# A change to a kernel

A Trainium2 kernel in raw Bass. Each change is traced through the code before it is run; then its result is given, and at the end why.

## The inputs

The reference program's inputs, by name, type and shape:

~~~text
x: float32 [2, 256, 256]
ctx_1024: float32 [2, 4096, 256]
mask_1x1xSxS2_bk1: bool [1, 1, 256, 4096]
L0_xattn_w_q: float32 [256, 256]
L0_xattn_b_q: float32 [256]
L0_xattn_w_k: float32 [256, 256]
L0_xattn_b_k: float32 [256]
L0_xattn_w_v: float32 [256, 256]
L0_xattn_b_v: float32 [256]
L0_xattn_w_o: float32 [256, 256]
L0_xattn_b_o: float32 [256]
L0_attn_Wq: float32 [256, 256]
L0_attn_Wk: float32 [256, 256]
L0_attn_Wv: float32 [512, 256]
L0_attn_Wg: float32 [512, 256]
L0_attn_Wo: float32 [256, 512]
L0_attn_gnorm_w: float32 [128]
L0_ffn_gate_w: float32 [256, 8]
L0_ffn_gate_b: float32 [8]
L0_ffn_expert_w: float32 [8, 256, 256]
L0_ffn_expert_b: float32 [8, 256]
~~~

## The kernel

This version passes the check below. Parts that the changes do not touch are left out, as marked.

~~~python
from contextlib import ExitStack, contextmanager
import numpy as np
import concourse.bass as bass
from concourse import mybir
F32 = mybir.dt.float32
BF16 = mybir.dt.bfloat16
I32 = mybir.dt.int32
F32R = mybir.dt.float32r
U8 = mybir.dt.uint8
U16 = mybir.dt.uint16
ALU = mybir.AluOpType
ACT = mybir.ActivationFunctionType
AXX = mybir.AxisListType.X
AXXY = mybir.AxisListType.XY
P = 128
NB = 2
NQ = 256
D = 256
# ... lines 19 to 21 left out
QT = NQ // P
TT = NB * QT
KIN = D // P
KB = 7
CH = KB * P
HC = CH // 2
G = 4
# ... lines 29 to 31 left out
PADV = 32
# ... lines 33 to 40 left out
MROW = NPROD * DK
COLS = 32
KROWS = MROW + 4
# ... lines 44 to 49 left out
NE = 8
# ... lines 51 to 85 left out
    GENERAL_RING += [("m", m) for m in TILES_AT[n_]]
A0, QB, S0, OB, XB = 0, 2, 4, 6, 7
XN_BANKS = (XB, S0)
XB_USES = [("rows", 0)]
for n_ in range(NU):
    XB_USES += [("out", OUT_AT[n_])] if n_ in OUT_AT else []
    XB_USES += [("rows", ROWS_AT[n_])] if n_ in ROWS_AT else []
XB_USES += [("out", STAGES - 1)]
XB_AT = {what: n for n, what in enumerate(XB_USES)}
# ... lines 95 to 104 stand in the diff
       "prob_ready": 2 * NU, "prob_used": NU, "outT_ready": STAGES, "out_turned": STAGES, "scaled": STAGES,
       "combined": STAGES, "hide_ready": 1, "pad_taken": 1, "masks_loaded": 32, "ctx_loaded0": 16, "ctx_loaded1": 16,
       "mrows_loaded0": 8 * STAGES, "mrows_loaded1": 8 * STAGES,
       "k_stacked0": 96, "k_stacked1": 96, "k_stacked2": 96, "k_stacked3": 96,
       "dve_chain": DVE_CHAIN}
LOOP_ONLY = ("diff_ready", "alpha_ready", "scaled", "hide_ready", "pad_taken", "masks_loaded")
TURNS = [("at", 0), ("at", 1), ("n2", 0), ("n2", 1), ("at", 2), ("at", 3), ("qk", 0), ("n2", 2), ("qk", 1),
         ("n2", 3), ("qk", 2), ("qk", 3), ("y", 0), ("y", 1), ("n3", 0), ("n3", 1),
         ("y", 2), ("y", 3), ("w", 0), ("n3", 2), ("n3", 3), ("w", 2)]
# ... lines 114 to 117 left out
TB, SIDE = 0, 2
AT_BANKS = (0, 1, 5, 6)
TWO_BANKS = 6
def turn_bank(kind, t):
    n = TURN_AT[kind, t]
    return OTHER_BANK.get((kind, t), TB) if n >= TWO_BANKS else n % 2
def side_bank(kind, t):
    return {("ro", 1): RET_BANKS[0], ("ro", 3): RET_BANKS[3]}.get((kind, t), SIDE)
PAIR_BANKS = (5, 6, 1, 7)
LONE = 4
RET_BANKS = (1, 7, 3, 4)
OTHER_BANK = {("y", 1): RET_BANKS[1], ("n3", 1): RET_BANKS[1], ("y", 3): RET_BANKS[2], ("n3", 3): RET_BANKS[2]}
def ret_place(t, h):
    first = (t % QT * 2 + h % 2) * RDV
    return RET_BANKS[t // QT * 2 + h // 2], slice(first, first + RDV)
class Chunk:
    def __init__(self, sems, it, loop):
        self.sems, self.it, self.loop = sems, it, loop
# ... lines 136 to 165 left out
def build(nc, a):
    with ExitStack() as ctx:
        place = {}
        def sb(name, shape, dt=F32):
            place[name] = nc.sbuf_base
            return ctx.enter_context(nc.sbuf_tensor(name, shape, dt))
# ... lines 172 to 178 left out
        x_in = sb("x_in", [P, TT, D])
        xbo = sb("xbo", [P, TT, D])
        xn = sb("xn", [P, TT, D])
        xnT = sb("xnT", [P, KIN, TT * P])
        wq = sb("wq", [P, KIN, D])
        wk = sb("wk", [P, KIN, D])
        wv = sb("wv", [P, KIN, D])
        wo = sb("wo", [P, KIN, D])
        bq = sb("bq", [P, KIN])
        bq4 = sb("bq4", [P, KIN])
        bk = sb("bk", [P, KIN])
        bv = sb("bv", [P, KIN])
        bo_row = sb("bo_row", [P, D])
        w_late = sb("w_late", [P, KIN * (2 * D + 2 * NV) + (NV // P) * D])
        gn = sb("gn", [P, 1])
        rope = sb("rope", [P, 2, QT, RDK // 2])
# ... lines 195 to 201 stand in the diff
        signs = sb("signs", [P, 2], BF16)
        minus = sb("minus", [P, 1])
        limit = sb("limit", [1, 1])
        early_sums = sb("early_sums", [P, 3])
        odd_row = sb("odd_row", [1, 512])
        any_odd = sb("any_odd", [1, 1])
        flags = sb("flags", [P, NBLK])
        wnd = sb("wnd", [1, 12, NCH])
        first_of = sb("first_of", [1, NCH])
# ... lines 211 to 218 left out
        x1 = mask_room[:, 0:TT * D].rearrange("p (t c) -> p t c", t=TT)
        x2 = mask_room[:, TT * D:2 * TT * D].rearrange("p (t c) -> p t c", t=TT)
# ... lines 221 to 239 left out
        mpart = sb("mpart", [P, 2, QT, 4, G], BF16)
        mrows = sb("mrows", [4 * G, 2, NQ], BF16)
        acc = sb("acc", [P, STAGES, TILES, E1])
        rsum = sb("rsum", [P, STAGES, TILES])
        stats = sb("stats", [P, TT, 6])
        moments = sb("moments", [P, TT, 2])
        glog = sb("glog", [P, TT, NE])
        gexp = sb("gexp", [P, TT, NE])
        nwts = sb("nwts", [P, TT, NE])
# ... lines 249 to 255 stand in the diff
        kpart_room = kpart[:, :, :, :].rearrange("p f c k -> p (f c k)")
        qparts = [room[:, 0:3 * TT * P // 2].bitcast(BF16).rearrange("p (c t) -> p c t", c=3)
                  for room in (xbo[:, :, :].rearrange("p t c -> p (t c)"), acc[:, :, :, :].rearrange("p s i e -> p (s i e)"))]
        q_rest = prob[:, :, :].rearrange("p a b -> p (a b)")[:, (PROBS - 2) * 2 * NQ:].rearrange("p (n q) -> p n q", n=NB * KIN)
        w_ret = w_late[:, 0:KIN * (2 * D + 2 * NV)].rearrange("p (c n) -> p c n", c=KIN)
        w_reto = w_late[:, KIN * (2 * D + 2 * NV):].rearrange("p (c n) -> p c n", c=NV // P)
        half = NKEY // 4
        sums = w_late[:, 0:half].bitcast(U16)
        sums2 = w_late[:, half:half + half // 2].bitcast(U16)
# ... lines 265 to 273 left out
        w_exp = [ctx_room[:, 0:NE * D].rearrange("p (e n) -> p e n", e=NE),
                 kpart_room[:, 0:2 * NE * D].bitcast(F32).rearrange("p (e n) -> p e n", e=NE)]
        ret_cols = KIN * (2 * D + 2 * NV)
        ret_high = sb_over("kstack", 0, "ret_high", [P, KIN, 2 * D + 2 * NV])
        ret_low = sb_over("w_late", 0, "ret_low", [P, KIN, 2 * D + 2 * NV])
        exp_high = sb_over("kstack", 4 * ret_cols, "exp_high", [P, KIN, NE, D])
        exp_low = [sb_over(of, 0, f"exp_low_{of}", [P, NE, D]) for of in ("ctxT", "kpart")]
        gate_parts = sb("gate_parts", [P, KIN, 2, NE], F32R)
# ... lines 282 to 296 left out
        at_tok = late2[:, 0:TT * D].rearrange("p (t c) -> p t c", t=TT)
        y_tok = late2[:, 1024:1024 + TT * NV].rearrange("p (t c) -> p t c", t=TT)
        bank = ctx.enter_context(nc.psum_tensor("bank", [P, 8, 512], F32))
        xbank_b = bank[:, XB, :].bitcast(BF16)
        names = """rows_of_one rows_begun rows_copied x_loaded x_second index_loaded wk_loaded wq_loaded wv_loaded w_loaded wo_loaded late_loaded const_ready ident_ready ones_ready
# ... lines 302 to 305 left out
            sq_ready y_ready var_ready root_ready side_ready side_taken neg_max exp_ready w_ready pair_ready pair_read
            dve_post out_written settled windows_added ret_loaded experts_loaded split high_taken""".split()
# ... lines 308 to 310 left out
        only = Chunk({n: sem(n) for n in [*(n for n in PER if n not in LOOP_ONLY), *("first_k_" + n for n in ("hi", "taken", "mid", "cut"))]}, 0, False)
# ... lines 312 to 326 left out
        def _(sp):
            def load_x(b, loaded):
                tiles = slice(QT * b, QT * b + QT)
# ... lines 330 to 334 left out
            load_ctx(0, slice(0, HC), s["ctx_half"])
            load_x(0, s["x_loaded"])
            load_ctx(0, slice(HC, CH), only["ctx_loaded0"])
# ... lines 338 to 347 left out
            def stack_edges(n, loaded):
                b, f = divmod(n, KIN)
                sp.dma_start(kstack[MROW:KROWS, b, f * HF:(f + 1) * HF, :], edge[:, :].unsqueeze(1).to_broadcast([KROWS - MROW, HF, CH])
# ... lines 351 to 360 left out
            def load_rows(c, st):
                b, g = divmod(st, NG)
                sp.wait_ge(*c.at("mrows_ready", st + 1))
                sp.dma_start(qstack[MROW:KROWS, G * g:G * g + G, b, :], mrows[:, st % 2, :]).then_inc(c[f"mrows_loaded{st % 2}"], 16)
            def late_weights():
                sp.dma_start(w_ret[:, :, :], a["w_ret"].rearrange("(c p) n -> p c n", p=P)).then_inc(s["ret_loaded"], 16)
                sp.dma_start(w_reto[:, :, :], a["w_reto"].rearrange("(c p) n -> p c n", p=P)).then_inc(s["late_loaded"], 16)
            def late_constants():
                sp.dma_start(bo_row[:, :], a["bo"].rearrange("(a n) -> a n", a=1).to_broadcast([P, D])).then_inc(s["w_loaded"], 16)
# ... lines 370 to 376 stand in the diff
                sp.dma_start(gb_row[:, :], a["gb"].rearrange("(a n) -> a n", a=1).to_broadcast([P, NE])).then_inc(s["late_loaded"], 16)
            def late_experts():
                sp.dma_start(w_exp[0], a["w_exp"][:, 0:P, :].rearrange("e p n -> p e n")).then_inc(s["experts_loaded"], 16)
                sp.dma_start(w_exp[1], a["w_exp"][:, P:2 * P, :].rearrange("e p n -> p e n")).then_inc(s["experts_loaded"], 16)
            def write_out():
                for t in range(TT):
                    sp.wait_ge(s["pair_read"], NE * (t + 1))
                    sp.wait_ge(s["side_taken"], SIDE_AT["bias", t // QT] + 1)
                    sp.dma_start(a["out"][t * P:(t + 1) * P, :], x_in[:, t, :]).then_inc(s["out_written"], 16)
# ... lines 386 to 398 left out
            load_ctx(1, slice(0, CH), only["ctx_loaded1"])
# ... lines 400 to 457 left out
        def _(pool):
# ... lines 459 to 468 left out
            pool.memset(edge[0:1, :], 0.0).then_inc(s["edge_ready"], 1)
            pool.wait_ge(s["edge_ready"], 2)
            pool.memset(kstack[MROW:KROWS, 0, 0:HF, :].rearrange("r h k -> r (h k)").bitcast(F32), TWO_ONES).then_inc(s["ones_ready"], 1)
            pool.wait_ge(s["ones_ready"], 1)
            def root(n, width, first=0):
                pool.wait_ge(s["var_ready"], n + 1)
                some = slice(first, first + width)
                pool.tensor_tensor(nw[:, 3, some], nw[:, 0, some], halves[:, 0:width], ALU.pow).then_inc(s["root_ready"], 1)
            def late_roots():
# ... lines 478 to 483 stand in the diff
            root(1, QT)
            pool.wait_ge(s["xn_ready"], TT)
            def scan():
                for t in range(QT):
                    pool.wait_ge(mask_loaded[t], 16)
                pool.tensor_copy(shown_late[:, :, :], mask_all[:, :, (FIRST + 1) * P:NKEY]).then_inc(s["odd_ready"], 1)
                pool.tensor_copy(hidden_early[:, :], mask_all[:, 1, EARLY // 2:EARLY]).then_inc(s["odd_ready"], 1)
            def keys_cut(c, n):
                f = n % KIN
# ... lines 493 to 504 left out
                pool.tensor_tensor(full, full, kpart[:, f, 0, :], ALU.subtract).then_inc(c["k_rest"], 1)
# ... lines 506 to 512 left out
                pool.tensor_tensor(kpart[:, f, 2, :], full, kpart[:, f, 1, :], ALU.subtract).then_inc(c["k_cut"], 1)
            def queries_cut(n):
# ... lines 515 to 519 left out
                pool.tensor_tensor(full, full, part[:, 0, :], ALU.subtract).then_inc(s["q_rest_mid"], 1)
# ... lines 521 to 523 left out
                pool.tensor_tensor(part[:, 2, :], full, part[:, 1, :], ALU.subtract).then_inc(s["q_cut"], 1)
# ... lines 525 to 536 left out
            def hide_all(c):
# ... lines 538 to 542 left out
                for kt in range(KB):
                    keys = slice(kt * P, (kt + 1) * P)
                    if kt < W0_OWN:
                        pool.tensor_scalar(hide_q[:, :, keys], mask_q[:, :, keys], HIDDEN, None, ALU.mult)
                        ins = pool.tensor_scalar(hide_k[:, kt, :], mask_k[:, kt, :], HIDDEN, None, ALU.mult)
                    else:
                        pool.tensor_scalar(hide_q[:, :, keys], mask_q[:, :, keys], pad[:, 0:1], HIDDEN, ALU.add, ALU.mult)
                        ins = pool.tensor_scalar(hide_k[:, kt, :], mask_k[:, kt, :], pad[:, 0:1], HIDDEN, ALU.add, ALU.mult)
# ... lines 551 to 559 left out
            def split_late(after):
                pool.wait_ge(s["ret_loaded"], 16)
                pool.tensor_copy(ret_high[:, :, :], w_ret[:, :, :]).then_inc(s["split"], 1)
                pool.wait_ge(s["split"], 1)
                def ret_rest(c):
                    pool.tensor_tensor(ret_low[:, c, :], w_ret[:, c, :], ret_high[:, c, :].bitcast(F32), ALU.subtract).then_inc(s["split"], 1)
                def exp_whole(c):
                    pool.tensor_copy(exp_high[:, c, :, :], w_exp[c]).then_inc(s["split"], 1)
                    pool.wait_ge(s["split"], SPLIT_EXPERT[c])
                def exp_rest(c, i):
                    some = slice(i * NE // 2, (i + 1) * NE // 2)
                    pool.tensor_tensor(exp_low[c][:, some, :], w_exp[c][:, some, :], exp_high[:, c, some, :].bitcast(F32), ALU.subtract
                                       ).then_inc(s["split"], 1)
# ... lines 573 to 575 left out
                pool.wait_ge(s["late_loaded"], 16 * LATE_LOADS)
                pool.tensor_copy(gate_parts[:, :, 0, :], w_gate[:, :, :]).then_inc(s["split"], 1)
                pool.wait_ge(s["split"], SPLIT_RET + 1)
                pool.tensor_tensor(gate_parts[:, :, 1, :], w_gate[:, :, :], gate_parts[:, :, 0, :].bitcast(F32), ALU.subtract).then_inc(s["split"], 1)
                pool.wait_ge(s["experts_loaded"], 32)
                exp_whole(0)
                exp_rest(0, 0)
                after(1)
                exp_rest(0, 1)
                exp_whole(1)
# ... lines 586 to 591 stand in the diff
                else:
                    pool.wait_ge(s["at_ready"], QT)
            with pool.If(fast > 0):
                pool.wait_ge(s["q_cut"], 3)
                pool.wait_ge(*only.at("max_cut", 2))
                keys_cut(only, 2)
                pool.wait_ge(*only.at("max_cut", 3))
                keys_cut(only, 3)
                pool.wait_ge(*only.at("max_cut", 4))
                stream_and_bias()
# ... lines 602 to 604 left out
            with pool.If(fast < 1):
# ... lines 606 to 613 left out
                with each_window(pool, count) as c:
# ... lines 615 to 617 left out
                    for st in range(STAGES):
                        pool.wait_ge(*c.at("alpha_ready", st + 1))
                        settle(pool)
                        pool.tensor_tensor(acc[:, st, :, :], acc[:, st, :, :],
                                           alpha[:, st % 4, :].unsqueeze(2).to_broadcast([P, TILES, E1]), ALU.mult).then_inc(c["scaled"], 1)
# ... lines 623 to 627 left out
        def _(pe):
# ... lines 629 to 633 left out
            def turn_first(b):
# ... lines 635 to 638 left out
                for t in range(QT):
                    pe.wait_ge(s["xn_ready"], QT * b + t + 1)
                    for f in range(KIN):
                        mm = pe.transpose(bank[:, XN_BANKS[b], f * NQ + t * P:f * NQ + (t + 1) * P], xn[:, QT * b + t, f * P:(f + 1) * P], ident[:, :])
                mm.then_inc(s["xnT_ready"], 1)
            def queries(n):
# ... lines 645 to 649 left out
                for i in range(KIN):
                    mm = pe.matmul(out, wq[:, i, f * P:(f + 1) * P], xnT[:, i, b * NQ:(b + 1) * NQ], start=(i == 0), stop=(i == KIN - 1),
                                   skip_group_check=True)
                mm.then_inc(s["q_ready"], 1)
# ... lines 654 to 666 left out
            def keys_half(c, n, h, rows=range(KIN)):
# ... lines 668 to 674 left out
                for i in rows:
                    mm = pe.matmul(bank[:, c.key_banks(n) + h, 0:HC], wk[:, i, f * P:(f + 1) * P], ctxT[:, b, i, h * HC:(h + 1) * HC],
                                   start=(i == 0), stop=(i == KIN - 1), skip_group_check=True)
                if KIN - 1 in rows:
                    mm.then_inc(c["k_ready"], 1)
# ... lines 680 to 684 left out
            def value_blocks(c, b, blocks, out):
                for k in blocks:
                    for i in range(KIN):
                        mm = pe.matmul(out[:, (k - blocks[0]) * D:(k - blocks[0] + 1) * D], ctxT[:, b, i, k * P:(k + 1) * P], wv[:, i, :],
                                       start=(i == 0), stop=(i == KIN - 1))
                mm.then_inc(c["v_ready"], 1)
# ... lines 691 to 699 left out
            def max_tile(c, m):
# ... lines 701 to 720 left out
                for half_ in range(2):
                    out = bank[:, pair + half_, 0:HC]
                    if not c.loop:
                        for j4 in range(0, P, COLS):
                            mm = pe.matmul(out[j4:j4 + COLS, :], qstack[0:MROW + 1, h, b, qt * P + j4:qt * P + j4 + COLS],
                                           kstack[0:MROW + 1, b, h, half_ * HC:(half_ + 1) * HC], start=True, stop=True,
                                           tile_position=(0, j4), skip_group_check=True)
                    else:
                        pe.matmul(out, qstack[0:MROW + 1, h, b, qt * P:(qt + 1) * P], kstack[0:MROW + 1, b, h, half_ * HC:(half_ + 1) * HC],
                                  start=True, stop=False, skip_group_check=True)
                        mm = pe.matmul(out, identb[:, :], hide_q[:, qt, half_ * HC:(half_ + 1) * HC], start=False, stop=True, skip_group_check=True)
                mm.then_inc(c["max_ready"], 1)
# ... lines 733 to 739 left out
            def turn_rows(c, st):
                pe.wait_ge(*c.at("max_cut", st + 1))
                take_last_bank(c, "rows", st)
                for qt in range(QT):
                    mm = pe.transpose(xbank_b[0:4 * G, qt * P:(qt + 1) * P],
                                      mpart[:, st % 2, qt, :, :].rearrange("p c h -> p (c h)"), identb[:, :])
                mm.then_inc(c["rows_turned"], 1)
            def first_rows():
# ... lines 748 to 751 left out
                for half_, where in enumerate((XB, OB)):
                    for hh in range(2):
                        for qt in range(QT):
                            mm = pe.matmul(bank[MROW:KROWS, where, hh * NQ + qt * P:hh * NQ + (qt + 1) * P],
                                           mpart[:, 0, qt, :, 2 * half_ + hh], identb[:, :], start=True, stop=True,
                                           tile_position=(0, MROW), skip_group_check=True)
                    mm.then_inc(only["rows_turned"] if half_ else s["rows_begun"], 1)
            def straight_rows(st):
                pe.wait_ge(*only.at("max_cut", st + 1))
                take_last_bank(only, "rows", st)
                for j in range(G):
                    for qt in range(QT):
                        mm = pe.transpose(xbank_b[MROW:KROWS, j * NQ + qt * P:j * NQ + (qt + 1) * P], mpart[:, st % 2, qt, :, j], identb[:, :],
                                          tile_position=(0, MROW))
                mm.then_inc(only["rows_turned"], 1)
            def turn_outputs(c, st):
                pe.wait_ge(*c.at("outT_ready", st + 1))
                take_last_bank(c, "out", st)
                for qt in range(QT):
                    mm = pe.transpose(bank[:, XB, qt * P:(qt + 1) * P], outT[:, st % 2, qt * P:(qt + 1) * P], ident[:, :])
                mm.then_inc(c["out_turned"], 1)
            def scores(c, u, jj):
# ... lines 774 to 787 left out
                for hh in range(2):
                    h = G * g + 2 * jj + hh
                    if not c.loop:
                        for j4 in range(0, P, COLS):
                            mm = pe.matmul(out[j4:j4 + COLS, hh * NQ:(hh + 1) * NQ], kstack[0:KROWS, b, h, kt * P + j4:kt * P + j4 + COLS],
                                           qstack[0:KROWS, h, b, :], start=True, stop=True, tile_position=(0, j4), skip_group_check=True)
                        continue
                    pe.matmul(out[:, hh * NQ:(hh + 1) * NQ], kstack[0:KROWS, b, h, kt * P:(kt + 1) * P], qstack[0:KROWS, h, b, :],
                              start=(hh == 0), stop=False, skip_group_check=True)
                if c.loop:
                    mm = pe.matmul(out, identb[:, :], hide_k[:, kt, :].unsqueeze(1).to_broadcast([P, 2, NQ]),
                                   start=False, stop=True, skip_group_check=True)
                mm.then_inc(c["score_ready"], 1)
            def weighted(c, u):
# ... lines 802 to 806 left out
                for j in range(G):
                    e = (G * g + j) * E1
                    mm = pe.matmul(bank[32 * j:32 * j + PADV, OB, 0:NQ], vals[:, b, kt, e:e + PADV],
                                   prob[:, (2 * u + j // 2) % PROBS, (j % 2) * NQ:(j % 2 + 1) * NQ], start=(kt == 0), stop=(kt == KB - 1),
                                   tile_position=(0, 32 * j), skip_group_check=True)
                mm.then_inc(c["prob_used"], 1)
# ... lines 813 to 847 left out
            def turn(kind, t, out, src, blocks, width=P):
                assert TURNS[len(turns)] == (kind, t)
                before = len(turns) - 1 if len(turns) < TWO_BANKS or (kind, t) in OTHER_BANK else len(turns)
                if before > 0:
                    pe.wait_ge(s["turn_taken"], before)
                for f in range(blocks):
                    mm = pe.transpose(out[:, f * P:(f + 1) * P], src[:, f * width:(f + 1) * width], ident[:, :])
                mm.then_inc(s["turned"], 1)
                turns.append((kind, t))
# ... lines 857 to 864 left out
            def attention_out(t):
                pe.wait_ge(s["wo_loaded"], 32)
                taken("at", t)
                for c in range(KIN):
                    mm = pe.matmul(bank[:, AT_BANKS[t], 0:D], xnT[:, c, t * P:(t + 1) * P], wo[:, c, :], start=(c == 0), stop=(c == KIN - 1))
                mm.then_inc(s["o_ready"], 1)
            def turn_at(t):
                pe.wait_ge(s["at_ready"], t + 1)
                turn("at", t, bank[:, turn_bank("at", t), :], at_tok[:, t, :], KIN)
            def turn_xn(kind, t):
                pe.wait_ge(s[kind + "_ready"], t + 1)
                turn(kind, t, bank[:, turn_bank(kind, t), :], xn[:, t, :], KIN)
            def project_ret(t, m, halves=(0, 1)):
# ... lines 878 to 880 left out
                cols = slice(m * 512, (m + 1) * 512)
# ... lines 882 to 885 left out
                for c in halves:
                    mm = pe.matmul(bank[:, 2 + m, :], xn_low[:, c, t * P:(t + 1) * P], ret_high[:, c, cols], start=False, stop=(c == KIN - 1))
                if KIN - 1 in halves:
                    mm.then_inc(s["proj_ready"], 1)
            def turn_first_half():
                pe.wait_ge(s["late_loaded"], 16 * LATE_LOADS)
                pe.wait_ge(s["split"], SPLIT_RET)
# ... lines 893 to 907 left out
            def tail_of_all(c):
                def turn_qk(t):
                    pe.wait_ge(s["rope_ready"], t + 1)
                    turn("qk", t, bank[:, TB, :], qk_rot[:, t % 2, :], 4)
# ... lines 912 to 948 left out
                def ret_values(r):
# ... lines 950 to 954 left out
                    cols = slice(h * RDV, (h + 1) * RDV)
# ... lines 956 to 958 left out
                    pe.matmul(early, w[:, 0:P], v_tok[:, 2 * b, cols], start=True, stop=True, skip_group_check=True)
                    pe.matmul(late_, w[:, P:2 * P], v_tok[:, 2 * b, cols], start=True, stop=False, skip_group_check=True)
                    pe.matmul(late_, w[:, 2 * P:3 * P], v_tok[:, 2 * b + 1, cols],
                              start=False, stop=True, skip_group_check=True).then_inc(s["ret_ready"], 1)
# ... lines 963 to 973 left out
                def retention_out(t):
# ... lines 975 to 977 left out
                    for c in range(4):
                        mm = pe.matmul(out[:, 0:D], yT[:, c, t * P:(t + 1) * P], w_reto[:, c, :], start=(c == 0), stop=(c == 3))
                    mm.then_inc(s["side_ready"], 1)
                def turn_y(t):
                    pe.wait_ge(s["y_ready"], RH * QT * (t // QT) + (RH if t % QT == 0 else RH * QT) + (RH // 2 if t % QT == 0 else 0))
                    turn("y", t, bank[:, turn_bank("y", t), :], y_tok[:, t, :], 4)
                def logits(t):
                    pe.wait_ge(s["split"], SPLIT_ALL)
                    taken("n3", t)
                    out = side("logit", t)
                    for c in range(KIN):
                        both = gate_parts[:, c, :, :].rearrange("p i e -> p (i e)")
                        for i, part in enumerate((xn_high, xn_low)):
                            mm = pe.matmul(out[:, 0:2 * NE], part[:, c, t * P:(t + 1) * P], both, start=(c == i == 0), stop=(c == i == KIN - 1))
                    mm.then_inc(s["side_ready"], 1)
                def split_product(out, t, c, experts):
                    high, low = xn_high[:, c, t * P:(t + 1) * P], xn_low[:, c, t * P:(t + 1) * P]
                    pe.matmul(out, high, exp_high[:, c, experts, :], start=(c == 0), stop=False, skip_group_check=True)
                    pe.matmul(out, high, exp_low[c][:, experts, :], start=False, stop=False, skip_group_check=True)
                    return pe.matmul(out, low, exp_high[:, c, experts, :], start=False, stop=(c == KIN - 1), skip_group_check=True)
                def pair(t, pr, halves=(0, 1)):
                    m = t * (NE // 2) + pr
                    if m >= len(PAIR_BANKS) and 0 in halves:
                        pe.wait_ge(s["pair_read"], 2 * (m - len(PAIR_BANKS) + 1))
                    for c in halves:
                        mm = split_product(bank[:, PAIR_BANKS[m % 4], :], t, c, slice(2 * pr, 2 * pr + 2))
                    if KIN - 1 in halves:
                        mm.then_inc(s["pair_ready"], 1)
                def last_four():
                    for i in range(LONE):
                        m = (TT * NE - LONE) // 2 + i
                        pe.wait_ge(s["pair_read"], 2 * (m - len(PAIR_BANKS) + 1))
                        for c in range(KIN):
                            mm = split_product(bank[:, PAIR_BANKS[m % 4], 0:D], TT - 1, c, slice(NE - LONE + i, NE - LONE + i + 1))
# ... lines 1012 to 1023 stand in the diff
                ret_scores(RH + 1)
                turn_y(1)
                retention_out(0)
                retention_out(1)
                ret_values(RH)
                ret_scores(RH + 2)
                ret_scores(RH + 3)
                ret_values(RH + 1)
                ret_values(RH + 2)
# ... lines 1033 to 1065 left out
            def odd_late():
# ... lines 1067 to 1069 left out
                for i in range(2 * LATE // ODD_LATE):
                    pe.matmul(bank[0:1, OB, 0:ODD_LATE], signs[:, 0:1], shown[:, i * ODD_LATE:(i + 1) * ODD_LATE],
                              start=(i == 0), stop=(i == 2 * LATE // ODD_LATE - 1), skip_group_check=True)
            def odd_early():
                pe.wait_ge(s["odd_ready"], 2)
                for i in range(EARLY // 2 // ODD_EARLY):
                    pe.matmul(bank[0:1, OB, ODD_LATE:ODD_ALL], signs[:, 1:2], hidden_early[:, i * ODD_EARLY:(i + 1) * ODD_EARLY],
                              start=(i == 0), stop=(i == EARLY // 2 // ODD_EARLY - 1), skip_group_check=True)
            def odd_sums():
                pe.wait_ge(s["early_summed"], 2)
                pe.wait_ge(s["uneven"], 1)
                pe.matmul(bank[0:1, OB, ODD_ALL:ODD_SUMS], minus[:, :], early_sums[:, :], start=True, stop=True,
                          skip_group_check=True).then_inc(s["odd_summed"], 1)
# ... lines 1083 to 1152 left out
        def _(act):
# ... lines 1154 to 1161 left out
            def first_row():
# ... lines 1163 to 1167 left out
                act.dma_start(kstack[MROW:MROW + 1, 0, 0:HF, :], edge[0:1, :].unsqueeze(1).to_broadcast([1, HF, CH])).then_inc(only["k_stacked0"], 16)
# ... lines 1169 to 1202 left out
            def values_out(c, n):
# ... lines 1204 to 1210 left out
                act.copy(vals[:, b, blocks[0]:blocks[0] + nk, 0:NH * E1].rearrange("p k (h e) -> p k h e", e=E1)[:, :, :, 0:DK],
                         src[:, 0:nk * D].rearrange("p (k h d) -> p k h d", k=nk, h=NH)).then_inc(c["v_evac"], 1)
# ... lines 1213 to 1266 left out
            def take_turn(kind, t, out, src, **how):
                assert TURNS[len(takes)] == (kind, t)
                act.wait_ge(s["turned"], len(takes) + 1)
                act.activation(out, src, ACT.Identity if "bias" in how else ACT.Copy, **how).then_inc(s["turn_taken"], 1)
                takes.append((kind, t))
            def take_xn(kind, t):
                assert TURNS[len(takes)] == (kind, t)
                act.wait_ge(s["turned"], len(takes) + 1)
                act.copy(xn_high[:, :, t * P:(t + 1) * P], bank[:, turn_bank(kind, t), 0:D].rearrange("p (f q) -> p f q", f=KIN)
                         ).then_inc(s["high_taken"], 1)
                takes.append((kind, t))
            def take_at(t):
                act.wait_ge(s["turned"], TURN_AT["at", t] + 1)
                act.activation(xnT[:, 0, t * P:(t + 1) * P], bank[:, turn_bank("at", t), 0:P], ACT.Identity, bias=bv[:, 0:1])
                take_turn("at", t, xnT[:, 1, t * P:(t + 1) * P], bank[:, turn_bank("at", t), P:2 * P], bias=bv[:, 1:2])
            def tail_of_all():
# ... lines 1283 to 1290 left out
                def take_qk(t):
                    take_turn("qk", t, qkT[:, :, t * P:(t + 1) * P], bank[:, TB, :].rearrange("p (f q) -> p f q", f=4))
# ... lines 1293 to 1295 left out
                        act.wait_ge(s["sq_ready"], QT * (2 * two + 2))
                    for t in range(QT * b, QT * b + QT):
                        for h in range(2 * two, 2 * two + 2):
                            where, cols = ret_place(t, h)
                            act.activation(squares[:, t % 2, h * RDV:(h + 1) * RDV], bank[:, where, cols],
                                           ACT.Square, accum_out=sumsq[:, t, h:h + 1]).then_inc(s["sq_ready"], 1)
                def take_y(t):
                    take_turn("y", t, yT[:, :, t * P:(t + 1) * P], bank[:, turn_bank("y", t), :].rearrange("p (f q) -> p f q", f=4), scale=gn[:, 0:1])
                def gate_exp(t):
                    act.wait_ge(s["neg_max"], t // QT + 1)
# ... lines 1306 to 1312 stand in the diff
                    if t:
                        take_qk(t - 1)
                    take_v(t)
                    if t:
                        take_xn("n2", t + 1)
                    gate(t)
                take_qk(TT - 2)
                squares_of(0, 0)
                squares_of(0, 1)
                take_v(TT - 1)
                take_qk(TT - 1)
                gate(TT - 1)
                act.wait_ge(s["late_loaded"], 16 * LATE_LOADS)
# ... lines 1326 to 1398 left out
        def _(dve):
# ... lines 1400 to 1407 left out
            def post(ins, wait=True):
                then("dve_post", ins, wait)
# ... lines 1410 to 1415 left out
            def normalize(which, src, tiles, done, between=(), scale=1.0):
# ... lines 1417 to 1419 left out
                dve.tensor_scalar(nw[:, 0, 0:m], moments[:, t0:t0 + m, 1], scale ** -2, EPS * scale ** -2, ALU.mult, ALU.add).then_inc(s["var_ready"], 1)
                rsqrt(between)
                for t in tiles:
                    dve.tensor_scalar(xn[:, t, :], src[:, t, :], moments[:, t, 0:1], nw[:, 3, t - t0:t - t0 + 1],
                                      ALU.subtract, ALU.mult).then_inc(s[done], 1)
# ... lines 1425 to 1438 left out
            def first_rest(h):
                part = slice(h * HC, (h + 1) * HC)
# ... lines 1441 to 1445 left out
                return dve.scalar_tensor_tensor(rest[:, part], bank[:, only.key_banks(0) + h, 0:HC], bk[:, 0:1], kpart[:, 0, 0, part], ALU.add, ALU.subtract)
# ... lines 1447 to 1451 left out
            dve.tensor_tensor(kpart[:, 0, 2, :], rest, kpart[:, 0, 1, :], ALU.subtract).then_inc(only["first_k_cut"], 1)
            part = qparts[0][:, :, 0:NQ]
            dve.wait_ge(s["q0_hi"], 1)
            dve.scalar_tensor_tensor(q_rest[:, 0, :], bank[:, QB, 0:NQ], bq4[:, 0:1], part[:, 0, :], ALU.add, ALU.subtract).then_inc(s["q0_taken"], 1)
# ... lines 1456 to 1458 left out
            dve.tensor_tensor(part[:, 2, :], q_rest[:, 0, :], part[:, 1, :], ALU.subtract).then_inc(s["q0_cut"], 1)
            first_layernorm(1)
            dve.wait_ge(s["first_row"], 2)
            dve.scalar_tensor_tensor(early_sums[:, 2:3], hidden_from[:, :], float(NQ), hidden_from[:, :], ALU.subtract, ALU.mult).then_inc(s["uneven"], 1)
# ... lines 1463 to 1479 left out
            def list_windows():
# ... lines 1481 to 1488 left out
                pre(dve.tensor_scalar(code[:, 0, :], index[:, :], float(KB), float(W0_OWN + 1 - KB), ALU.mult, ALU.add))
# ... lines 1490 to 1495 left out
                pre(dve.tensor_tensor(wnd[:, 1, :], wnd[:, 7, :], starts, ALU.mult))
                pre(dve.tensor_reduce(first_of[:, 0:1], wnd[:, 1, :], AXX, ALU.max))
                pre(dve.tensor_reduce(wnd[:, 11, 0:1], wnd[:, 7, :], AXX, ALU.add))
                pre(dve.tensor_scalar(wnd[:, 11, 1:2], wnd[:, 11, 0:1], 1.0, 0.0, ALU.subtract, ALU.max))
                dve.tensor_scalar(n_windows[:, :], wnd[:, 11, 0:1], 1.0, None, ALU.max).then_inc(s["more_ready"], 1)
                dve.scalar_tensor_tensor(pad_row[:, :], index[:, :], wnd[:, 11, 1:2], wnd[:, 7, 0:1].to_broadcast([1, NCH]),
                                         ALU.is_equal, ALU.mult).then_inc(s["sums_ready"], 1)
                for r in range(1, NCH):
                    pre(dve.scalar_tensor_tensor(wnd[:, 1 + r, :], wnd[:, r, :], first_of[:, r - 1:r], wnd[:, r, :], ALU.is_lt, ALU.mult))
                    pre(dve.tensor_reduce(first_of[:, r:r + 1], wnd[:, 1 + r, :], AXX, ALU.max))
                dve.wait_ge(s["more_ready"], 1)
                dve.tensor_scalar(chunk_list[:, :], first_of[:, :], 1.0, 0.0, ALU.subtract, ALU.max).then_inc(s["more_ready"], 1)
# ... lines 1508 to 1525 left out
            def new_maximum(c, st):
                mp = mpart[:, st % 2, :, :, :]
                if c.loop:
# ... lines 1529 to 1532 left out
                    dve.tensor_tensor(mdiff[:, st % 2, :], mnew[:, :], mrun[:, st, :], ALU.subtract).then_inc(c["diff_ready"], 1)
# ... lines 1534 to 1539 left out
                link(c, dve.tensor_tensor(mrest[:, :, :], mv, mp[:, :, 1, :], ALU.subtract), wait=False)
                link(c, dve.tensor_tensor(mp[:, :, 2, :], mv, mp[:, :, 1, :], ALU.subtract))
                dve.tensor_tensor(mp[:, :, 3, :], mrest[:, :, :], mp[:, :, 2, :], ALU.subtract).then_inc(c["max_cut"], 1)
# ... lines 1543 to 1578 left out
            def tokens_of(b, members):
                groups, first = slice(members[0], members[-1] + 1), members[0] - b * NG
                post(dve.reciprocal(rsum[:, groups, :], acc[:, groups, :, DK]))
                for qt in range(QT):
                    av = acc[:, groups, qt * G:(qt + 1) * G, 0:DK]
                    rv = rsum[:, groups, qt * G:(qt + 1) * G].unsqueeze(3).to_broadcast([P, len(members), G, DK])
                    out = at_tok[:, b * QT + qt, :].rearrange("p (g h d) -> p g h d", g=NG, h=G)[:, first:first + len(members)]
                    ins = dve.tensor_tensor(out, av, rv, ALU.mult)
# ... lines 1587 to 1597 left out
            def take_stream():
                for t in range(QT):
                    dve.wait_ge(s["turned"], TURN_AT["n2", t] + 1)
                    dve.tensor_copy(xn_high[:, :, t * P:(t + 1) * P], bank[:, turn_bank("n2", t), 0:D].rearrange("p (f q) -> p f q", f=KIN)
                                    ).then_inc(s["high_taken"], 1)
                    take_low("n2", t)
            def take_low(kind, t):
                n = t + 1 + (TT if kind == "n3" else 0)
                dve.wait_ge(s["high_taken"], n)
                dve.tensor_tensor(xn_low[:, :, t * P:(t + 1) * P], bank[:, turn_bank(kind, t), 0:D].rearrange("p (f q) -> p f q", f=KIN),
                                  xn_high[:, :, t * P:(t + 1) * P].bitcast(F32), ALU.subtract).then_inc(s["turn_taken"], 1)
            def first_stream(b):
                dve.wait_ge(s["xbo_ready"], TT)
                for t in range(QT * b, QT * b + QT):
                    dve.wait_ge(s["o_ready"], t + 1)
                    dve.tensor_tensor(x1[:, t, :], bank[:, AT_BANKS[t], 0:D], xbo[:, t, :], ALU.add).then_inc(s["x1_taken"], 1)
                dve.wait_ge(s["x1_taken"], QT * (b + 1))
            def tail_of_all(begun):
                tokens_of(1, range(2 * NG - 1 if begun else NG, 2 * NG))
                dve.wait_ge(s["late_loaded"], 16 * LATE_LOADS)
                HP = 2 * RH
                def rope_products(t):
                    dve.wait_ge(s["proj_ready"], 3 * t + 1)
                    qk = bank[:, 2, :].rearrange("p (h e) -> p h e", e=RDK // 2)
                    co, si = (rope[:, i, t % 2, :].unsqueeze(1).to_broadcast([P, 2 * HP, RDK // 2]) for i in (0, 1))
                    xc, xs = (ropes[:, i, :].rearrange("p (h e) -> p h e", e=RDK // 2) for i in (0, 1))
                    post(dve.tensor_tensor(xc, qk, co, ALU.mult))
                    dve.tensor_tensor(xs, qk, si, ALU.mult).then_inc(s["rope_read"], 1)
# ... lines 1626 to 1629 left out
                def rope_first(t):
                    if t >= 2:
                        dve.wait_ge(s["turned"], TURN_AT["qk", t - 2] + 1)
                    post(dve.tensor_tensor(rotated(t)[:, :, 0, :], c4[:, :, 0, :], s4[:, :, 1, :], ALU.subtract), False)
                def rope_second(t):
                    dve.tensor_tensor(rotated(t)[:, :, 1, :], c4[:, :, 1, :], s4[:, :, 0, :], ALU.add).then_inc(s["rope_ready"], 1)
                def gate_product(t):
                    dve.wait_ge(s["tanh_ready"], t + 1)
                    dve.scalar_tensor_tensor(gated[:, t, :], tanh_g[:, t % 2, :], 1.0, bank[:, 4, :], ALU.add, ALU.mult).then_inc(s["gated_ready"], 1)
# ... lines 1639 to 1649 left out
                def decay_weights(r):
# ... lines 1651 to 1653 left out
                    dve.tensor_tensor(attn[:, r % 2, :], bank[:, 5 + r % 2, 0:3 * P], decay[:, r % RH, :], ALU.mult).then_inc(s["att_done"], 1)
                four = QT * RH // 2
                def variances(b):
                    for two in range(2):
                        dve.wait_ge(s["sq_ready"], QT * RH * b + four * (two + 1))
                        sums = sumsq[:, QT * b:QT * (b + 1), 2 * two:2 * two + 2]
                        dve.tensor_scalar(nw[:, 0, four * two:four * (two + 1)].rearrange("p (t h) -> p t h", t=QT), sums,
                                          4.0 / RDV, 4.0 * EPS, ALU.mult, ALU.add).then_inc(s["var_ready"], 1)
                def norm_and_gate(b):
                    tiles = range(QT * b, QT * b + QT)
                    dve.wait_ge(s["gated_ready"], tiles[-1] + 1)
                    for two in range(2):
                        rsqrt()
                        for t in tiles:
                            for h in range(2 * two, 2 * two + 2):
                                where, src = ret_place(t, h)
                                cols = slice(h * RDV, (h + 1) * RDV)
                                i = four * two + t % QT * 2 + h % 2
                                dve.scalar_tensor_tensor(y_tok[:, t, cols], bank[:, where, src], nw[:, 3, i:i + 1],
                                                         gated[:, t, cols], ALU.mult, ALU.mult).then_inc(s["y_ready"], 1)
                def second_stream(b, between=(), amid=lambda: None):
                    tiles = range(QT * b, QT * b + QT)
                    for t in tiles:
# ... lines 1677 to 1680 left out
                        dve.tensor_tensor(x2[:, t, :], bank[:, side_bank("ro", t), 0:D], x1[:, t, :], ALU.add).then_inc(s["side_taken"], 1)
# ... lines 1682 to 1684 left out
                def gate_logits(b):
                    tiles = range(QT * b, QT * b + QT)
                    both = slice(QT * b, QT * b + QT)
                    for t in tiles:
                        n_ = SIDE_AT["logit", t] + 1
                        dve.wait_ge(s["side_ready"], n_)
                        post(dve.tensor_tensor(glog[:, t, :], bank[:, SIDE, 0:NE], gb_row[:, :], ALU.add))
                        dve.tensor_tensor(glog[:, t, :], bank[:, SIDE, NE:2 * NE], glog[:, t, :], ALU.add).then_inc(s["side_taken"], 1)
                    dve.wait_ge(s["side_taken"], n_)
                    dve.tensor_reduce(gmax[:, both], glog[:, both, :], AXX, ALU.max, negate=True).then_inc(s["neg_max"], 1)
                def gate_weights(b):
                    both = slice(QT * b, QT * b + QT)
                    def wide(i):
                        return gw1[:, i, :].unsqueeze(2).to_broadcast([P, QT, NE])
                    dve.wait_ge(s["exp_ready"], QT * (b + 1))
                    post(dve.reciprocal(gw1[:, 0, :], gsum[:, both]))
                    post(dve.tensor_tensor(glog[:, both, :], gexp[:, both, :], wide(0), ALU.mult))
                    post(dve.scalar_tensor_tensor(gexp[:, both, :], glog[:, both, :], 0.1, glog[:, both, :], ALU.is_ge, ALU.mult))
# ... lines 1703 to 1710 stand in the diff
                        lone = t * NE + e >= TT * NE - LONE
                        if lone:
                            m = (TT * NE - LONE) // 2 + t * NE + e - (TT * NE - LONE)
                        dve.wait_ge(s["pair_ready"], m + 1)
                        half_ = 0 if lone else e % 2
                        src = bank[:, PAIR_BANKS[m % 4], half_ * D:(half_ + 1) * D]
                        dve.scalar_tensor_tensor(x_in[:, t, :], src, nwts[:, t, e:e + 1], x_in[:, t, :] if e else x2[:, t, :], ALU.mult, ALU.add).then_inc(s["pair_read"], 1)
                        dve.wait_ge(s["pair_read"], t * NE + e + 1)
                def add_biases(b):
                    n_ = SIDE_AT["bias", b] + 1
                    both = x_in[:, QT * b:QT * (b + 1), :].rearrange("p t c -> p (t c)")
                    dve.wait_ge(s["side_ready"], n_)
                    dve.tensor_tensor(both, both, bank[:, SIDE, :], ALU.add).then_inc(s["side_taken"], 1)
# ... lines 1724 to 1733 left out
                dve.wait_ge(s["rope_ready"], TT)
                gate_product(TT - 1)
                decay_weights(RH)
                decay_weights(RH + 1)
                second_stream(0, [lambda: decay_weights(RH + 2)])
                decay_weights(RH + 3)
                take_low("n3", 0)
                take_low("n3", 1)
                variances(1)
# ... lines 1743 to 1748 stand in the diff
                add_experts(1, range(2, 4))
                take_low("n3", 2)
                add_experts(1, range(4, 5))
                take_low("n3", 3)
                add_experts(1, range(5, 7))
# ... lines 1754 to 1760 stand in the diff
            for m in range(FIRST_TILES):
                take_maximum(only, m)
            fast = is_fast(dve)
            with dve.If(fast > 0):
                steps(only)
                tail_of_all(True)
            count["dve_post"] = 0
            count["roots"] = NB
            with dve.If(fast < 1):
# ... lines 1770 to 1801 left out
def kernel(**inputs):
# ... lines 1803 to 1806 left out
    arrays = {
        "x": g["x"].reshape(NB * NQ, D),
# ... lines 1809 to 1816 left out
        "w_exp": g["L0_ffn_expert_w"], "b_exp": g["L0_ffn_expert_b"],
# ... lines 1818 to 1825 left out
    args["out"] = nc.dram_tensor("out_x", (NB * NQ, D), F32, kind="ExternalOutput").ap()
    build(nc, args)
    r = run(nc, [{f"in_{k}": v for k, v in arrays.items()}], core_ids=[0])
    return r.results[0]["out_x"].reshape(NB, NQ, D)
~~~

## The check

Each version is built for the chip and then run in the instruction-level simulator with its race detector on. The run must end, and the outputs must be finite and agree with the reference within bounds. A version can fail by a data race, a semaphore race, a deadlock, NaN or inf, wrong values, a read of memory that it has not written, or a refusal by the build. The simulator fills memory that was never written with NaN and refuses most reads of bytes that still belong to an earlier tile.

## Change 1, to the kernel above

~~~diff
--- before.py
+++ after.py
@@ -95,10 +95,11 @@
 LAST_STEPS = NU - 10
 assert LAST_STEPS > max(TILE_STEP)
 DVE_CHAIN = 5 * STAGES
-LATE_LOADS = 7
+LATE_LOADS = 9
+BROWS, BLOW = 40, 32
 SPLIT_RET = 3
 SPLIT_EXPERT = (6, 9)
-SPLIT_ALL = 11
+SPLIT_ALL = 14
 PER = {"k_ready": 8, "k_hi": 4, "k_rest": 4, "k_taken": 4, "k_mid": 4, "k_cut": 4, "v_ready": NVP + 2, "v_evac": NVP + 2,
        "max_ready": NT, "max_read": NT, "diff_ready": STAGES,
        "max_cut": STAGES, "alpha_ready": STAGES, "rows_turned": STAGES, "mrows_ready": STAGES, "score_ready": 2 * NU,
@@ -195,7 +196,7 @@
         decay = sb("decay", [P, RH, 3 * P])
         w_gate = sb("w_gate", [P, KIN, NE])
         gb_row = sb("gb_row", [P, NE])
-        b_exp = sb("b_exp", [NE, D])
+        b_exp = sb("b_exp", [BROWS, D])
         index = sb("index", [1, NCH])
         code = sb("code", [1, 2, NCH])
         blocks = sb("blocks", [P, NBLK])
@@ -249,7 +250,9 @@
         gmax = sb("gmax", [P, TT])
         gsum = sb("gsum", [P, TT])
         gw1 = sb("gw1", [P, 4, QT])
-        wT = sb("wT", [NE, TT, P])
+        wT = sb("wT", [BROWS, TT, P], F32R)
+        b_parts = sb("b_parts", [BROWS, D], F32R)
+        w_parts = sb("w_parts", [P, TT, BROWS], F32R)
         nw = sb("nw", [P, 4, QT * RH])
         halves = sb("halves", [P, QT * RH])
         sumsq = sb("sumsq", [P, TT, RH])
@@ -370,7 +373,8 @@
                 sp.dma_start(wo[:, :, :], a["wo"].rearrange("(c p) n -> p c n", p=P)).then_inc(s["wo_loaded"], 16)
                 sp.dma_start(bv[:, :], a["bv"]).then_inc(s["wo_loaded"], 16)
                 sp.dma_start(w_gate[:, :, :], a["w_gate"].rearrange("(c p) n -> p c n", p=P)).then_inc(s["late_loaded"], 16)
-                sp.dma_start(b_exp[:, :], a["b_exp"]).then_inc(s["late_loaded"], 16)
+                for row in (0, NE, BLOW):
+                    sp.dma_start(b_exp[row:row + NE, :], a["b_exp"]).then_inc(s["late_loaded"], 16)
                 sp.dma_start(rope[:, :, :, :], a["rope"]).then_inc(s["late_loaded"], 16)
                 sp.dma_start(decay[:, :, :], a["decay"]).then_inc(s["late_loaded"], 16)
                 sp.dma_start(gn[:, :], a["gn"].rearrange("(p a) -> p a", a=1)).then_inc(s["late_loaded"], 16)
@@ -478,6 +482,8 @@
                 four = QT * RH // 2
                 for n, (width, first) in enumerate(((QT, 0), (QT, 0), (four, 0), (four, four), (QT, 0), (four, 0), (four, four), (QT, 0))):
                     root(NB + n, width, first)
+            pool.memset(b_parts[:, :].bitcast(F32), 0.0)
+            pool.memset(w_parts[:, :, :].bitcast(F32), 0.0)
             pool.memset(halves[:, :], -0.5).then_inc(s["root_ready"], 1)
             pool.wait_ge(s["root_ready"], 1)
             root(0, QT)
@@ -586,6 +592,12 @@
                 exp_rest(1, 0)
                 after(2)
                 exp_rest(1, 1)
+                pool.tensor_copy(b_parts[0:2 * NE, :], b_exp[0:2 * NE, :]).then_inc(s["split"], 1)
+                pool.wait_ge(s["split"], SPLIT_ALL - 2)
+                pool.tensor_copy(b_parts[BLOW:BROWS, :], b_exp[BLOW:BROWS, :]).then_inc(s["split"], 1)
+                pool.wait_ge(s["split"], SPLIT_ALL - 1)
+                pool.tensor_tensor(b_parts[BLOW:BROWS, :], b_exp[BLOW:BROWS, :], b_parts[BLOW:BROWS, :].bitcast(F32), ALU.subtract).then_inc(s["split"], 1)
+                pool.wait_ge(s["split"], SPLIT_ALL)
             def between_cuts(i):
                 if i < 2:
                     pool.wait_ge(*only.at("max_cut", 6 + i))
@@ -1012,12 +1024,12 @@
                         mm.then_inc(s["pair_ready"], 1)
                 def turn_weights(t):
                     pe.wait_ge(s["w_ready"], t // QT + 1)
-                    turn("w", t, bank[0:NE, TB, :], nwts[:, t:t + QT, :].rearrange("p t e -> p (t e)"), QT, NE)
+                    turn("w", t, bank[0:BROWS, TB, :], w_parts[:, t:t + QT, :].bitcast(F32).rearrange("p t e -> p (t e)"), QT, BROWS)
                 def biases(b):
                     taken("w", QT * b)
                     out = side("bias", b)
                     for i in range(QT):
-                        mm = pe.matmul(out[:, i * D:(i + 1) * D], wT[:, QT * b + i, :], b_exp[:, :], start=True, stop=True, skip_group_check=True)
+                        mm = pe.matmul(out[:, i * D:(i + 1) * D], wT[:, QT * b + i, :], b_parts[:, :], start=True, stop=True, skip_group_check=True)
                     mm.then_inc(s["side_ready"], 1)
                 turn_y(0)
                 ret_scores(RH)
@@ -1306,7 +1318,7 @@
                     act.activation(gexp[:, t, :], glog[:, t, :], ACT.Exp, bias=gmax[:, t:t + 1], accum_out=gsum[:, t:t + 1]).then_inc(s["exp_ready"], 1)
                 def take_weights(t):
                     n = QT
-                    take_turn("w", t, wT[:, t:t + n, :], bank[0:NE, TB, 0:n * P].rearrange("e (t q) -> e t q", t=n))
+                    take_turn("w", t, wT[:, t:t + n, :], bank[0:BROWS, TB, 0:n * P].rearrange("e (t q) -> e t q", t=n))
                 take_at(2)
                 take_at(3)
                 for t in range(TT - 1):
@@ -1703,8 +1715,14 @@
                     post(dve.tensor_reduce(gw1[:, 1, :], gexp[:, both, :], AXX, ALU.add))
                     post(dve.scalar_tensor_tensor(gw1[:, 2, :], gw1[:, 1, :], 0.0, gw1[:, 1, :], ALU.is_equal, ALU.add))
                     post(dve.reciprocal(gw1[:, 3, :], gw1[:, 2, :]))
-                    dve.tensor_tensor(nwts[:, both, :], gexp[:, both, :], wide(3), ALU.mult).then_inc(s["w_ready"], 1)
-                    dve.wait_ge(s["w_ready"], b + 1)
+                    post(dve.tensor_tensor(nwts[:, both, :], gexp[:, both, :], wide(3), ALU.mult))
+                def weight_parts(b):
+                    both = slice(QT * b, QT * b + QT)
+                    high = w_parts[:, both, :].rearrange("p t (i e) -> p t i e", e=NE)[:, :, 0::BLOW // NE, :]
+                    some = nwts[:, both, :].unsqueeze(2).to_broadcast([P, QT, 2, NE])
+                    post(dve.tensor_copy(high, some))
+                    dve.tensor_tensor(w_parts[:, both, NE:2 * NE], nwts[:, both, :], w_parts[:, both, 0:NE].bitcast(F32), ALU.subtract
+                                      ).then_inc(s["w_ready"], 1)
                 def add_experts(t, experts):
                     for e in experts:
                         m = t * (NE // 2) + e // 2
@@ -1743,6 +1761,7 @@
                 gate_logits(0)
                 norm_and_gate(1)
                 gate_weights(0)
+                weight_parts(0)
                 add_experts(0, range(0, 6))
                 second_stream(1, [lambda e=e: add_experts(1, [e]) for e in (0, 1)], lambda: add_experts(0, range(6, NE)))
                 add_biases(0)
@@ -1754,7 +1773,9 @@
                 gate_logits(1)
                 add_experts(1, range(7, NE))
                 gate_weights(1)
-                add_experts(2, range(NE))
+                add_experts(2, range(0, 2))
+                weight_parts(1)
+                add_experts(2, range(2, NE))
                 add_experts(3, range(0, 1))
                 add_biases(1)
                 add_experts(3, range(1, NE))
~~~

### Trace

1. The hunks in order.
- Constants: `LATE_LOADS` 7→9, `SPLIT_ALL` 11→14, new `BROWS=40`, `BLOW=32`.
- `b_exp` grows to [40, 256] F32.
- `wT` becomes [40, 4, 128] F32R; new `b_parts` [40, 256] and `w_parts` [128, 4, 40], both F32R.
- SP: three DMAs into `b_exp` rows 0:8, 8:16, 32:40, each +16 on `late_loaded`.
- Pool: two memsets through `.bitcast(F32)` on `b_parts` and `w_parts`, with no increment of their own.
- Pool `split_late`: three new instructions on `b_parts`, each +1 on `split`.
- PE `turn_weights`: transposes `w_parts` into `bank[0:40, TB]`; `biases` reads `b_parts`.
- ACT `take_weights`: copies 40 partitions of `TB` into `wT`.
- DVE: the `nwts` write becomes a `post`; `weight_parts` writes `w_parts` and increments `w_ready`.
- DVE order: `weight_parts(0)` follows `gate_weights(0)`; `weight_parts(1)` follows `add_experts(2, range(0, 2))`.

2. Does `late_loaded` reach 144? The passing code has seven loads: `w_reto`, `w_gate`, `b_exp`, `rope`, `decay`, `gn`, `gb_row`. One becomes three, giving nine, and 9×16 = 144. Every printed wait uses `16 * LATE_LOADS`, the full count. The three destinations are disjoint row ranges.

3. Does `split` count out? `ret_high` gives 1, two `ret_rest` give 3 (`SPLIT_RET`), the gate pair 4 and 5, `exp_whole(0)` 6, its rests 7 and 8, `exp_whole(1)` 9, its rests 10 and 11. This matches `SPLIT_EXPERT = (6, 9)` and the old 11. The new copy of rows 0:16 gives 12, waited as `SPLIT_ALL - 2`; the copy of 32:40 gives 13, waited as `SPLIT_ALL - 1`; the subtract gives 14. Is a wait for 12 met by different increments? Twelve increments exist on `split` at that point, so 12 needs all of them. The same holds for 13 and 14. The PE wait `pe.wait_ge(s["split"], SPLIT_ALL)` in `logits` is reached since no new Pool instruction waits on PE.

4. Are the `b_exp` reads written? The reads are rows 0:16 and 32:40, exactly the loaded rows; 16:32 are never read. They stand behind `pool.wait_ge(s["late_loaded"], 16 * LATE_LOADS)` earlier in `split_late`. The subtract has both inputs and its output at partition 32, a quadrant start, so the start partitions agree.

5. Are the memsets complete before later writes and reads? The two memsets carry no increment. The next line is `pool.memset(halves[:, :], -0.5).then_inc(s["root_ready"], 1)` and then `pool.wait_ge(s["root_ready"], 1)`. The Trainium skill, "TensorE: Matmul & The Clock Gate", states that the GpSimd queue is strict FIFO per Q7 core. The Trainium skill, "GPSIMD Engine Reference", states that each core serves its own 16 partitions, takes its next instruction after finishing its share of the current one, and that an instruction completes when all eight cores have drained their writes. `halves` spans 128 partitions, so each core runs its share of both memsets before its share of `halves`, and `root_ready` = 1 follows all of them. Pool's later writes to `b_parts` come after that wait. DVE's writes to `w_parts` come after `rsqrt()` calls; their body is left out, but `root` increments `root_ready` only after that wait and DVE consumes `nw[:, 3]` from it. PE reads follow `split` = 14 and `w_ready`. The chain holds; its first link is one increment covering two earlier instructions.

6. What does `weight_parts` write? `rearrange("p t (i e) -> p t i e", e=8)` gives i = 0..4; `0::BLOW // NE` is `0::4`, selecting i = 0 and 4, columns 0:8 and 32:40, shape [128, 2, 2, 8], equal to `some`. Both get the rounded weight wh. After the `post` wait, the subtract writes columns 8:16 with w − wh. Columns 16:32 keep the memset's zeros. For b = 0 the tiles are 0:2, for b = 1 tiles 2:4, so no overlap with PE's read of the other pair. Inputs and output all start at partition 0.

7. Is the product the same bias? After the transpose `wT` rows hold wh (0:8), wl (8:16), 0 (16:32), wh (32:40). `b_parts` rows hold bh (0:8), bh (8:16), 0 (16:32), bl (32:40). The contraction over 40 rows is wh·bh + wl·bh + wh·bl, the true product short of wl·bl. The ACT copy rounds wh, already rounded, unchanged. This is the three-term scheme of `split_product`, with a second-order remainder.

8. Do the transposes fit? In `turn`, src is [128, 80]; block f reads columns f·40:(f+1)·40 and writes `bank[0:40, TB, f*128:(f+1)*128]`, columns 0:256 of a 512-column bank. For t = 0 and t = 2, `take_weights` reads `bank[0:40, TB, 0:256]`, the same area. The output now reaches quadrant 1 of bank 0. `TB` is used only by turns, and `turn` waits `turn_taken >= len(turns)`, so all earlier takes are done. Nothing accumulates there. `biases` uses `start=True, stop=True` per half, as before.

9. Is `b_parts` ready at `biases`? `biases` has no `split` wait itself. It waits `taken("w", ...)`, which follows `w_ready`, which follows `gate_logits`, which follows `side_ready` from `logits`, which follows `split >= 14`. PE also passed that wait in its own stream. Ordered twice over.

10. The removed `dve.wait_ge(s["w_ready"], b + 1)` protected `nwts` for `add_experts`. `post` defaults to `wait=True` and takes that role for both `weight_parts` and `add_experts(2, range(0, 2))`. `post` counts through `count["dve_post"]`, reset for the second branch; `then` is left out. `w_ready` still gets two increments, the second issued only after `pair_read` waits that lie well after the first, and PE waits 1 then 2.

11. Does delaying `weight_parts(1)` close a cycle? DVE now needs `pair_ready >= 9` (t = 2, e = 0 and 1, m = 8) before `w_ready` = 2. A cycle needs PE to place `turn_weights(2)` before `pair(2, 0)`. PE's order there is left out. Pair 8 itself needs `pair_read >= 10`, met during tile 1. No printed line forms a cycle. `add_biases(1)` and `write_out` keep their waits.

12. Operand legality. Both matmul operands are F32R at partition 0 with 40 rows; `logits` already multiplies F32R parts that Pool wrote by `tensor_copy`, and DVE `take_stream` writes `xn_high` likewise. All DMAs are F32 to F32 on SP, no cast. New in kind are a memset through an F32 view into a tile later read as F32R (`b_parts` rows 16:32) and an F32 view of `w_parts` as transpose input. On the first, the Trainium skill does not say; zero is exact in either type, and the point stays a small open risk. Space grows by 1024 + 640 bytes per partition; the total cannot be formed.

13. Weighing. No fault is certain on the printed lines. Possible ones, in order met: a build objection to the F32 memset feeding an F32R matmul, a race report on the uncounted memsets, a cycle in PE's unprinted order. The riskiest new access is Pool's and DVE's overwrite of the memset tiles, closed by `pool.wait_ge(s["root_ready"], 1)` after the `halves` memset. The version is expected to pass.

Verdict before the run: it passes the check (chance of passing: 66 in 100).

### Result

The version passed the check. It also gave the right result on a Trainium2 chip.

## Why change 1 passed

A near version failed with a data race:

~~~text
RaceCondition: Serialization hazard (Pool instruction with Q7 core 0 reading SBUF partitions 32-47 then Pool instruction with Q7 core 2 reading SBUF partitions 32-47): the earlier instruction is Pool instruction #65 and engine Pool is only synchronized with Pool instructions through #64 when the current instruction issues; two Q7 cores both reading, or both writing, the same 16 SBUF partitions at the same time can corrupt data and hang the Pool engine (seen on trn2 hardware). Make the Pool engine wait for the earlier instruction's completion before it issues the current one.
Earlier instruction:
[cut]
~~~

From that version to this one:

~~~diff
--- before.py
+++ after.py
@@ -598,4 +598,5 @@
                 pool.wait_ge(s["split"], SPLIT_ALL - 1)
                 pool.tensor_tensor(b_parts[BLOW:BROWS, :], b_exp[BLOW:BROWS, :], b_parts[BLOW:BROWS, :].bitcast(F32), ALU.subtract).then_inc(s["split"], 1)
+                pool.wait_ge(s["split"], SPLIT_ALL)
             def between_cuts(i):
                 if i < 2:
~~~

The weak place is Pool's work on rows `BLOW:BROWS` (32:40). The near version lacks only `pool.wait_ge(s["split"], SPLIT_ALL)` after the subtract into `b_parts[BLOW:BROWS, :]`.

The deciding rule comes from the message: two Q7 cores must not both read, or both write, the same 16 partitions at once. It shows core 0 reading 32-47, then core 2 reading 32-47, with Pool synchronized through #64 only. #65 is likely the subtract, the last Pool instruction before the added wait. The later one is likely a 128-partition Pool instruction whose place is left out. No shared bytes are needed. The wait for 14 makes the subtract finish first. The wait for 12 likely guards the entry the same way, after `exp_rest(1, 1)` (removal not run).

The passing kernel ended `split_late` on `exp_rest(1, 1)` with no printed wait; that spans 128 partitions from 0, so core k handles 16k to 16k+15. Its offset memset, `kstack[MROW:KROWS, ...]`, is followed by a wait on `ones_ready`.

The near version on a chip: not run.

The trace in hindsight. The forecast was right. It missed the risk the near run shows: step 3 counted `split` to 14 correctly but never asked what Pool's own wait for 14 protects, and step 13 ranked the memsets first. Step 4 checked start partition 32 only for agreement. Step 5's core-to-partition mapping holds for tiles starting at 0; the cores are counted from the operand's start partition, so with start 32 core 0 handles 32-47.

Step 8 is false in "`TB` is used only by turns" and in "Nothing accumulates there": bank 0 is also `AT_BANKS[0]`, where `attention_out(0)` accumulates, earlier and harmlessly.

Steps 3, 5, 10 and 11 rested on left-out lines. The result settles the F32 memset under an F32R matmul, the uncounted memsets and the feared cycle.

To carry over. When a change adds a GpSimd instruction on a partition range that starts above 0, such as 32:40, check that Pool waits for completion both before and after it, even where the neighbouring Pool instruction touches other tensors and both only read.
